# A change to a kernel

A Trainium2 kernel in Tile for eight cores. Each change is traced through the code before it is run; then its result is given, and at the end why.

## The inputs

From the reference program:

~~~python
kernel_name = 'mk_adj_ffn_d2_adj_r2_845830'
~~~

The reference program's inputs, by name, type and shape, before any split over the cores:

~~~text
x: bfloat16 [2048, 256]
adj: bfloat16 [2048, 2048]
L0_gnn_Wgcn1: bfloat16 [256, 256]
L0_gnn_bgcn1: bfloat16 [256]
L0_gnn_Wgcn12: bfloat16 [256, 256]
L0_gnn_bgcn12: bfloat16 [256]
L0_ffn_Wg: bfloat16 [256, 16]
L0_ffn_bg: bfloat16 [16]
L0_ffn_W1: bfloat16 [16, 256, 1024]
L0_ffn_b1: bfloat16 [16, 1024]
L0_ffn_W2: bfloat16 [16, 1024, 256]
L0_ffn_b2: bfloat16 [16, 256]
L0_ffn_gamma: bfloat16 [256]
L0_ffn_beta: bfloat16 [256]
L1_gnn_W: bfloat16 [256, 256]
L1_ffn_Wg: bfloat16 [256, 8]
L1_ffn_W1: bfloat16 [8, 256, 1024]
L1_ffn_b1: bfloat16 [8, 1024]
L1_ffn_W2: bfloat16 [8, 1024, 256]
L1_ffn_b2: bfloat16 [8, 256]
~~~

## The kernel

This version passes the check below. Parts that the changes do not touch are left out, as marked.

~~~python
from concourse import bass, mybir
from concourse.masks import make_identity
BF = mybir.dt.bfloat16
F32 = mybir.dt.float32
I32 = mybir.dt.int32
A = mybir.AluOpType
AF = mybir.ActivationFunctionType
ET = mybir.EngineType
G = [list(range(8))]
CORES = ("core_a", "core_b", "hbm")
EPS = 1e-5
LOW, HIGH = -3.0e38, 3.0e38
LAYERS = {
    "L0": (16, 2, [(0, 0, 80), (1, 0, 80)], 80),
    "L1": (8, 1, [(0, 0, 64), (0, 64, 64)], 128),
# ... lines 16 to 22 left out
def kernel(tc, ins, outs):
    nc = tc.nc
    with (
        tc.sbuf_pool(name="cst", bufs=1) as cst,
        tc.sbuf_pool(name="wk", bufs=2) as wk,
        tc.psum_pool(name="pmm", bufs=7) as pmm,
        tc.psum_pool(name="pwm", bufs=1) as pwm,
        tc.manual_schedule(engines={ET.PE, ET.DVE, ET.Activation, ET.SP}),
    ):
        def mm(shape, dt=F32):
            return pmm.tile(shape, dt, tag="mm", name="mm")
        def sb(shape, dt=F32, name=None):
            return cst.tile(shape, dt, name=name)
        x0 = sb([128, 2, 256], BF, "x0")
        nc.sync.dma_start(out=x0[:], in_=ins["x"].rearrange("(h p) d -> p h d", p=128))
        ad = [sb([128, 2, 512], BF, f"ad{c}") for c in range(4)]
        for c in range(4):
            nc.sync.dma_start(out=ad[c][:], in_=ins["adj"][:, c * 512:(c + 1) * 512].rearrange("(h p) j -> p h j", p=128))
        def wload(name):
            w = sb([128, 2, 256], BF, "w_" + name)
            nc.sync.dma_start(out=w[:], in_=ins[name].rearrange("(k p) d -> p k d", p=128))
            return w
        def bcast(name, n):
            t = sb([128, n], BF, "b_" + name)
            nc.sync.dma_start(out=t[:], in_=ins[name].rearrange("(o n) -> o n", o=1).broadcast_to([128, n]))
            return t
        wg1 = wload("L0_gnn_Wgcn1")
        gb1 = sb([1, 256], BF, "gb1")
        nc.sync.dma_start(out=gb1[:], in_=ins["L0_gnn_bgcn1"].rearrange("(o n) -> o n", o=1))
        wg2 = wload("L0_gnn_Wgcn12")
        gb2 = bcast("L0_gnn_bgcn12", 256)
        wgr = {}
        for L in LAYERS:
            E = LAYERS[L][0]
            wgr[L] = sb([128, 2, E], BF, "wg" + L)
# ... lines 58 to 61 left out
        for L, (E, el, _, _) in LAYERS.items():
            b1r[L] = sb([8 * el, 128], BF, "b1r" + L)
            for l in range(el):
                nc.sync.dma_start(out=b1r[L][8 * l:8 * l + 8, :],
                                  in_=ins[L + "_ffn_b1"][bass.ds(pid * el + l, 1), :].rearrange("e (m p) -> (e m) p", p=128))
            b2s[L] = sb([E, 256], BF, "b2" + L)
# ... lines 68 to 71 left out
        w1s = {L: sb([128, v[1], 2, 1024], BF, "w1" + L) for L, v in LAYERS.items()}
        w2s = {L: sb([128, v[1], 8, 256], BF, "w2" + L) for L, v in LAYERS.items()}
        def load_experts(L, after):
            el = LAYERS[L][1]
            w1, w2 = w1s[L], w2s[L]
            nc.gpsimd.tensor_copy(w1[0:1, 0, 0, 0:1], after[0:1, 0, 0:1])
            nc.sync.dma_start(out=w1[:], in_=ins[L + "_ffn_W1"][bass.ds(pid * el, el)].rearrange("e (k p) n -> p e k n", p=128))
            nc.sync.dma_start(out=w2[:], in_=ins[L + "_ffn_W2"][bass.ds(pid * el, el)].rearrange("e (m p) d -> p e m d", p=128))
        wz = sb([128, 512], BF, "wz")
        nc.vector.memset(wz[:], 1.0)
        ones = wz[:, :128]
        idb = sb([128, 128], BF, "idb")
        make_identity(nc, idb[:])
        mhalf = sb([128, 4], F32, "mhalf")
        nc.vector.memset(mhalf[:], -0.5)
        idf = sb([128, 128], F32, "idf")
        nc.vector.tensor_copy(idf[:], idb[:])
        cmean = sb([128, 128], F32, "cmean")
        nc.vector.memset(cmean[:], 1.0 / 256)
        tri = sb([128, 128], BF, "tri")
        nc.gpsimd.memset(tri[:], 1.0)
        nc.gpsimd.affine_select(out=tri[:], in_=tri[:], compare_op=A.is_ge, fill=0.0, base=0,
                                pattern=[[1, 128]], channel_multiplier=-1)
        lgs = {L: sb([128, 2, v[0] + 6], F32, "lg" + L) for L, v in LAYERS.items()}
        for L in LAYERS:
            nc.vector.memset(lgs[L][:], LOW)
        pw = pwm.tile([128, 512], F32, name="pw")
# ... lines 99 to 104 stand in the diff
            st = wk.tile([128, 2, 6], F32, name="st")
            mv = wk.tile([128, 2, 2], F32, name="mv" + tag)
            ve = wk.tile([128, 2], F32, name="ve")
            rs = wk.tile([128, 2], F32, name="rs" + tag)
            for h in range(2):
                nc.vector.bn_stats(st[:, h], srcs[h])
            for h in range(2):
                nc.vector.bn_aggr(mv[:, h], st[:, h])
            if epsv is None:
                nc.vector.tensor_scalar(ve[:], mv[:, :, 1], EPS, None, A.add)
            else:
                nc.vector.tensor_tensor(ve[:], mv[:, :, 1], epsv, A.add)
            rsq(rs[:], ve[:], 2)
# ... lines 118 to 124 stand in the diff
            pt = mm([128, 2, 256], BF)
            for kk in range(2):
                for h in range(2):
                    o = (g % 2) * 256 + kk * 128
                    nc.tensor.transpose(pt[:, kk, h * 128:(h + 1) * 128], ad[g // 2][:, h, o:o + 128], idb[:])
            if eng == "v":
                nc.vector.tensor_copy(AT[g][:], pt[:])
            else:
                nc.scalar.copy(AT[g][:], pt[:])
        def deg_group(g):
            for h in range(2):
                for kk in range(2):
                    nc.tensor.matmul(pd[:, h:h + 1], AT[g][:, kk, h * 128:(h + 1) * 128], ones[:, 0:1],
                                     start=g == 0 and kk == 0 and h == 0, stop=g == 7 and kk == 1, skip_group_check=True)
        mv, rs = stats([x0[:, 0], x0[:, 1]], None, "a")
        at_group(0, "s")
        at_group(1, "s")
# ... lines 142 to 176 stand in the diff
                                                       repeat="R p d -> S p R d") for h in range(2)]
                for h in range(2):
                    cc.wait_inc(cc.sems[h], incs[h], acquire=[sb_out[h][:]])
        def half_tiles(name, dt=F32):
            return [sb([128, 256], dt, f"{name}{h}") for h in range(2)]
        def ev_tiles(name):
            return [sb([128, 8, 256], BF, f"{name}{h}") for h in range(2)]
        wcs = {}
        for L in LAYERS:
# ... lines 186 to 240 stand in the diff
        load_experts("L0", ev1[1])
        ev2 = ev_tiles("ev2")
        send_ag("g2", h1, ev2)
        def rows_gate(L, pl, rows):
            pt = [mm([128, 2, 128]) for h in range(2)]
            rT = [wk.tile([128, 2, 128], F32, name=f"rT{h}") for h in range(2)]
            for h in range(2):
                for k in range(2):
                    nc.tensor.transpose(pt[h][:, k], rows[h][:, k * 128:(k + 1) * 128], idf[:])
            nc.scalar.copy(rT[0][:], pt[0][:])
            nc.vector.tensor_copy(rT[1][:], pt[1][:])
            for h in range(2):
                for k in range(2):
                    nc.tensor.matmul(pl[:, h], rT[h][:, k], wcs[L][:, k], start=h == 0 and k == 0, stop=False, skip_group_check=True)
        pz = [mm([128, 256]) for h in range(2)]
        pl = mm([128, 2, 16])
        for h in range(2):
            nc.tensor.matmul(pz[h][:], idf[:], xbs[h][:], start=True, stop=False, skip_group_check=True)
        pwc = mm([128, 2, 16])
        for k in range(2):
            for d in range(2):
                nc.tensor.matmul(pwc[:, k], w12T[:, d, k * 128:(k + 1) * 128], wcs["L0"][:, d], start=d == 0, stop=d == 1)
        rows_gate("L0", pl, xbs)
        wch = sb([128, 2, 16], BF, "wch")
        wcl = sb([128, 2, 16], BF, "wcl")
        nc.vector.tensor_copy(wch[:], pwc[:])
        nc.vector.tensor_tensor(wcl[:], pwc[:], wch[:], A.subtract)
        b1s = {}
        for L, (E, el, _, _) in LAYERS.items():
            pt = mm([128, 8 * el], BF)
            nc.tensor.transpose(pt[:], b1r[L][:], idb[:8 * el, :8 * el])
            b1s[L] = sb([128, 8 * el], F32, "b1" + L)
            nc.scalar.copy(b1s[L][:], pt[:])
        iot = {}
        for c0, cw in ((0, 80), (64, 64)):
            t = sb([128, cw, 8], BF, f"iota{c0}")
# ... lines 277 to 290 stand in the diff
                    for r in range(8):
                        nc.tensor.matmul(pa[dh][:], ev[p][:, r, dh * 128:(dh + 1) * 128], AT[r][:, p],
                                         start=p == 0 and r == 0 and own is None, stop=p == 1 and r == 7,
                                         skip_group_check=True)
            nc.scalar.copy(aT[0][:], pa[0][:])
            nc.vector.tensor_copy(aT[1][:], pa[1][:])
            return aT
        def select(L):
            E, el, units, cap = LAYERS[L]
            lg = lgs[L]
            m8 = wk.tile([128, 2, 8], F32, name="m8")
            mr = wk.tile([128, 2, E + 6], F32, name="mr" + L)
            mask = wk.tile([128, 2, E], BF, name="mask" + L)
            for h in range(2):
                nc.vector.max(m8[:, h], lg[:, h, :E])
            nc.vector.memset(m8[:, :, 2:8], LOW)
            for h in range(2):
                nc.vector.match_replace(mr[:, h], m8[:, h], lg[:, h], HIGH)
            nc.vector.tensor_tensor(mask[:], mr[:, :, :E], lg[:, :, :E], A.not_equal)
            pp = mm([128, 2, E])
# ... lines 311 to 320 stand in the diff
            for i, (l, c0, cw) in enumerate(units):
                Ps.append(wk.tile([128, 2, cw, 8], BF, name=f"P{i}", tag=f"P{i}", bufs=1))
                Xs.append(wk.tile([128, 8, 2, cw], BF, name=f"Xs{i}", tag=f"Xs{i}", bufs=1))
                Xr.append(sb([128, 8, 2, cw], BF, f"Xr{L}{i}"))
            with tc.collective(replica_groups=G, shared_outs=[t[:] for t in Xr], sems=nu) as cc:
# ... lines 326 to 333 stand in the diff
                    n = 0
                    for b in range(nb):
                        for k in range(2):
                            pxs = mm([128, cb, 8])
                            for h in range(2):
                                nc.tensor.matmul(pxs[:].rearrange("p c d -> p (c d)"), f[h][:, k * 128:(k + 1) * 128],
                                                 Ps[i][:, h, b * cb:(b + 1) * cb].rearrange("p c d -> p (c d)"),
                                                 start=h == 0, stop=h == 1)
                            src = pxs[:].rearrange("p c d -> p d c")
                            dst = Xs[i][:, :, k, b * cb:(b + 1) * cb]
                            if n == 3 or (i == 1 and n % 2 == 1):
                                nc.vector.tensor_copy(dst, src)
                            else:
                                nc.scalar.copy(dst, src)
                            n += 1
                    incs.append(cc.remote_dma_broadcast_einops(
                        Xr[i][:].rearrange("p r k c -> p r (k c)"), Xs[i][:].rearrange("p r k c -> p r (k c)"),
                        remote_sem=cc.sems[i], rearrange="R p S f -> S p R f"))
                for i in range(nu):
                    cc.wait_inc(cc.sems[i], incs[i], acquire=[Xr[i][:]])
            return Ps, Xr
        def gates(L, m8, mask, rs):
            E, el, units, cap = LAYERS[L]
            lg = lgs[L]
            nm = wk.tile([128, 2], F32, name="nm")
            ex = wk.tile([128, 2, E], F32, name="ex" + L)
            sm = wk.tile([128, 2], F32, name="sm")
            gt = wk.tile([128, 2, E], F32, name="gt" + L)
            if rs is None:
                nc.vector.tensor_scalar(nm[:], m8[:, :, 0], -1.0, None, A.mult)
            else:
                nc.vector.scalar_tensor_tensor(nm[:], m8[:, :, 0], -1.0, rs[:], A.mult, A.mult)
            for h in range(2):
                nc.scalar.activation(ex[:, h], lg[:, h, :E], AF.Exp, bias=nm[:, h:h + 1],
                                     scale=1.0 if rs is None else rs[:, h:h + 1], accum_out=sm[:, h:h + 1])
            rsm = wk.tile([128, 2], F32, name="rsm")
            nc.vector.reciprocal(rsm[:], sm[:])
            for h in range(2):
                nc.vector.scalar_tensor_tensor(gt[:, h], ex[:, h], rsm[:, h:h + 1], mask[:, h], A.mult, A.mult)
            gtb = wk.tile([128, 2, E], BF, name="gtb" + L)
            if L == "L1":
                dm = wk.tile([128, 1], F32, name="dm")
                nc.scalar.activation(dm[:], sm[:, 0:1], AF.Gelu)
                tv = wk.tile([128, 2], F32, name="tv")
                nc.vector.reduce_sum(tv[:], gt[:], axis=mybir.AxisListType.X)
                nc.vector.tensor_scalar(tv[:], tv[:], 1e-6, None, A.add)
                nc.vector.reciprocal(tv[:], tv[:])
                for h in range(2):
# ... lines 382 to 412 stand in the diff
                        for h in range(2):
                            nc.tensor.transpose(pt[:, k, h * 128:(h + 1) * 128], f[h][:, k * 128:(k + 1) * 128], idb[:])
                    nc.vector.tensor_copy(fT[:], pt[:])
                    br = ov.tile([8 * E, 128], BF, name="br", bufs=1)
                    nc.sync.dma_start(out=br[:], in_=ins[L + "_ffn_b1"].rearrange("e (m p) -> (e m) p", p=128))
                    pb = mm([128, 8 * E], BF)
                    nc.tensor.transpose(pb[:], br[:], idb[:8 * E, :8 * E])
                    ba = ov.tile([128, 8 * E], F32, name="ba", bufs=1)
                    nc.vector.tensor_copy(ba[:], pb[:])
                    for e in range(E):
                        we1 = ov.tile([128, 2, 1024], BF, name="we1")
                        we2 = ov.tile([128, 8, 256], BF, name="we2")
                        nc.sync.dma_start(out=we1[:], in_=ins[L + "_ffn_W1"][e].rearrange("(k p) n -> p k n", p=128))
                        nc.sync.dma_start(out=we2[:], in_=ins[L + "_ffn_W2"][e].rearrange("(m p) d -> p m d", p=128))
                        ht = ov.tile([128, 8, 256], BF, name="hto")
                        for m in range(8):
                            ps = mm([128, 256])
                            for k in range(2):
                                nc.tensor.matmul(ps[:], we1[:, k, m * 128:(m + 1) * 128], fT[:, k], start=k == 0, stop=k == 1)
                            nc.scalar.activation(ht[:, m], ps[:], act, bias=ba[:, e * 8 + m:e * 8 + m + 1])
                        for h in range(2):
                            py = mm([128, 256])
# ... lines 435 to 465 stand in the diff
                    for q in range(qn):
# ... lines 467 to 477 stand in the diff
                if i == nu - 1:
                    c = (nq + 1) // 2
                    pieces += [(i, 0, c), (i, c, nq)]
# ... lines 481 to 504 stand in the diff
                if j == len(pieces) - 1:
                    warm(2)
                for h in range(2):
                    for q in range(q0, q1):
# ... lines 509 to 515 stand in the diff
                                 skip_group_check=True)
        for dh in range(2):
            for h in range(2):
# ... lines 519 to 526 stand in the diff
        f0b = half_tiles("f0b", BF)
        m8, mask, pos, pp = select("L0")
        nc.vector.scalar_tensor_tensor(nmr[:], mv[:, :, 0], -1.0, rs[:], A.mult, A.mult)
# ... lines 530 to 549 stand in the diff
        vec = wk.tile([128, 2], F32, name="vec")
        st = wk.tile([128, 2, 6], F32, name="st")
        x2 = half_tiles("x2")
        x2t = half_tiles("x2t")
        h2 = half_tiles("h2", BF)
        def half_stats(src, mvx, vex, rsx, h):
            nc.vector.bn_stats(st[:, h], src)
# ... lines 557 to 564 stand in the diff
        rsd = wk.tile([128, 2], F32, name="rsd")
        ved = wk.tile([128, 2], F32, name="ved")
        st = wk.tile([128, 2, 6], F32, name="st")
# ... lines 568 to 573 stand in the diff
            nc.vector.tensor_tensor(sc[:, h:h + 1], rsd[:, h:h + 1], dis1[:, h:h + 1], A.mult)
            nc.vector.scalar_tensor_tensor(nb[:, h:h + 1], mvd[:, h, 0:1], -1.0, sc[:, h:h + 1], A.mult, A.mult)
            nc.scalar.activation(h2[h][:], x2[h][:], AF.Identity, scale=sc[:, h:h + 1], bias=nb[:, h:h + 1])
        ev3 = ev_tiles("ev3")
        send_ag("g3", h2, ev3)
        x2s = half_tiles("x2s")
        for h in range(2):
# ... lines 581 to 587 stand in the diff
            for j in range(2):
                nc.tensor.matmul(pzT[j][:], wgl[:, dh, j * 128:(j + 1) * 128], aT[dh][:], start=dh == 0, stop=dh == 1)
        for dh in range(2):
            for h in range(2):
                nc.tensor.matmul(pz[h][:], aT[dh][:, h * 128:(h + 1) * 128], wgl[:, dh], start=dh == 0, stop=dh == 1)
        rT = [wk.tile([128, 256], F32, name=f"rTz{j}") for j in range(2)]
        nc.scalar.activation(rT[0][:], pzT[0][:], AF.Relu)
        nc.vector.tensor_scalar(rT[1][:], pzT[1][:], 0.0, None, A.max)
        for j in range(2):
# ... lines 597 to 626 stand in the diff
        fin = ev_tiles("fin")
        send_ag("fin", x4, fin)
        for h in range(2):
            nc.sync.dma_start(out=outs[0].rearrange("(r h p) d -> h p r d", p=128, h=2)[h], in_=fin[h][:])
~~~

## The check

Each version is built for the chip and then run in the instruction-level simulator with its race detector on. The run must end, and the outputs must be finite and agree with the reference within bounds. A version can fail by a data race, a semaphore race, a deadlock, NaN or inf, wrong values, a read of memory that it has not written, or a refusal by the build. The simulator fills memory that was never written with NaN and refuses most reads of bytes that still belong to an earlier tile. Tile gives a tile its slot at its first write; tiles of one tag take their slots in the order in which the code first writes them, while other ready work may be reordered; a deadlock over slots is found when the kernel is built.

## Change 1, to the kernel above

~~~diff
--- before.py
+++ after.py
@@ -99,6 +99,9 @@
         def warm(n, cols=512):
             for _ in range(n):
                 nc.tensor.matmul(pw[:, :cols], ones, wz[:, :cols], start=True, stop=True)
+        def tick(col, n):
+            nc.tensor.matmul(pw[0:1, :16], col, idf[:, :16], start=True, stop=True)
+            warm(n)
         def rsq(out, in_, n):
             nc.gpsimd.tensor_tensor(out, in_, mhalf[:, :n], A.pow)
         def stats(srcs, epsv, tag):
@@ -118,7 +121,7 @@
             return mv, rs
         def norm(out, src, mv, rs, h):
             nc.vector.tensor_scalar(out, src, mv[:, h, 0:1], rs[:, h:h + 1], A.subtract, A.mult)
-        warm(8)
+        warm(6)
         AT = [sb([128, 2, 256], BF, f"AT{g}") for g in range(8)]
         pd = mm([128, 2])
         def at_group(g, eng):
@@ -142,35 +145,36 @@
         hx = sb([128, 2, 256], BF, "hx")
         for h in range(2):
             norm(hx[:, h], x0[:, h], mv, rs, h)
-        at_group(2, "s")
+        at_group(2, "v")
+        at_group(3, "s")
         phx = mm([128, 2, 256], BF)
         for k in range(2):
             for h in range(2):
                 nc.tensor.transpose(phx[:, k, h * 128:(h + 1) * 128], hx[:, h, k * 128:(k + 1) * 128], idb[:])
         hxT = sb([128, 2, 256], BF, "hxT")
         nc.vector.tensor_copy(hxT[:], phx[:])
+        at_group(4, "v")
         deg_group(0)
-        at_group(3, "s")
         deg_group(1)
-        at_group(4, "v")
+        at_group(5, "s")
         deg_group(2)
+        deg_group(3)
+        at_group(6, "v")
+        at_group(7, "v")
+        deg_group(4)
+        deg_group(5)
         pS = [mm([128, 256]) for h in range(2)]
         for h in range(2):
             for k in range(2):
                 nc.tensor.matmul(pS[h][:], hxT[:, k, h * 128:(h + 1) * 128], wg1[:, k], start=k == 0, stop=k == 1)
-        at_group(5, "s")
-        deg_group(3)
-        at_group(6, "v")
-        deg_group(4)
-        at_group(7, "s")
-        for g in (5, 6, 7):
-            deg_group(g)
+        deg_group(6)
+        deg_group(7)
         degs = sb([128, 2, 2], F32, "degs")
+        disb = sb([128, 2, 2], F32, "disb")
+        dis, dis1 = disb[:, 0], disb[:, 1]
         nc.vector.tensor_copy(degs[:, 0], pd[:])
+        rsq(dis, degs[:, 0], 2)
         nc.vector.tensor_scalar(degs[:, 1], pd[:], 1.0, None, A.add)
-        disb = sb([128, 2, 2], F32, "disb")
-        rsq(disb[:].rearrange("p a b -> p (a b)"), degs[:].rearrange("p a b -> p (a b)"), 4)
-        dis, dis1 = disb[:, 0], disb[:, 1]
         def send_ag(name, parts, sb_out):
             with tc.collective(replica_groups=G, shared_outs=[t[:] for t in sb_out], sems=2) as cc:
                 incs = [cc.remote_dma_broadcast_einops(sb_out[h][:], parts[h][:], remote_sem=cc.sems[h],
@@ -186,55 +190,55 @@
             E = LAYERS[L][0]
             wf = sb([128, 2, E], F32, "wgf" + L)
             nc.scalar.copy(wf[:], wgr[L][:])
-            wcs[L] = (wf, sb([128, 2, E], F32, "wgc" + L))
+            wc = sb([128, 2, E], F32, "wgc" + L)
+            pc = mm([128, E])
+            for k in range(2):
+                nc.tensor.matmul(pc[:], cmean[:], wf[:, k], start=k == 0, stop=k == 1)
+            nc.vector.tensor_tensor(wc[:], wf[:], pc[:].unsqueeze(1).broadcast_to([128, 2, E]), A.subtract)
+            wcs[L] = wc
+        rdeg = sb([128, 2], F32, "rdeg")
+        nc.vector.reciprocal(rdeg[:], degs[:, 0])
         s1 = half_tiles("s1", BF)
         nc.vector.tensor_scalar(s1[0][:], pS[0][:], dis[:, 0:1], None, A.mult)
         nc.scalar.activation(s1[1][:], pS[1][:], AF.Copy, scale=dis[:, 1:2])
         ev1 = ev_tiles("ev1")
         send_ag("g1", s1, ev1)
-        rdeg = sb([128, 2], F32, "rdeg")
-        nc.vector.reciprocal(rdeg[:], degs[:, 0])
-        sdeg = sb([128, 2, 2], F32, "sdeg")
-        nc.vector.tensor_tensor(sdeg[:], degs[:], disb[:], A.mult)
-        pr = mm([1, 256])
-        for h in range(2):
-            nc.tensor.transpose(pr[:, h * 128:(h + 1) * 128], sdeg[:, 0, h:h + 1], idf[:])
-        sdh = sb([1, 256], BF, "sdh")
-        sdl = sb([1, 256], BF, "sdl")
-        nc.vector.tensor_copy(sdh[:], pr[:])
-        nc.vector.tensor_tensor(sdl[:], pr[:], sdh[:], A.subtract)
-        pz1 = [mm([128, 256]) for h in range(2)]
-        for h in range(2):
-            hs = slice(h * 128, (h + 1) * 128)
-            nc.tensor.matmul(pz1[h][:], sdh[:, hs], gb1[:], start=True, stop=False, skip_group_check=True)
-            nc.tensor.matmul(pz1[h][:], sdl[:, hs], gb1[:], start=False, stop=False, skip_group_check=True)
-        epd = sb([128, 2, 2], F32, "epd")
-        nc.vector.tensor_scalar(epd[:], degs[:], EPS, None, A.mult)
-        xbs = half_tiles("xbs")
-        for h in range(2):
-            nc.vector.tensor_tensor(xbs[h][:], x0[:, h], gb2[:], A.add)
-        for h in range(2):
-            nc.vector.tensor_scalar(xbs[h][:], xbs[h][:], sdeg[:, 0, h:h + 1], None, A.mult)
-        for L in LAYERS:
-            E = LAYERS[L][0]
-            wf, wc = wcs[L]
-            pc = mm([128, E])
-            for k in range(2):
-                nc.tensor.matmul(pc[:], cmean[:], wf[:, k], start=k == 0, stop=k == 1)
-            nc.vector.tensor_tensor(wc[:], wf[:], pc[:].unsqueeze(1).broadcast_to([128, 2, E]), A.subtract)
-        wcs = {L: v[1] for L, v in wcs.items()}
         pwt = mm([128, 2, 256], BF)
         for k in range(2):
             for d in range(2):
                 nc.tensor.transpose(pwt[:, d, k * 128:(k + 1) * 128], wg2[:, k, d * 128:(d + 1) * 128], idb[:])
         w12T = sb([128, 2, 256], F32, "w12T")
         nc.scalar.copy(w12T[:], pwt[:])
-        warm(3)
+        warm(10)
+        rsq(dis1, degs[:, 1], 2)
+        sdeg = sb([128, 2, 2], F32, "sdeg")
+        nc.vector.tensor_tensor(sdeg[:, 0], degs[:, 0], dis, A.mult)
+        pr = mm([1, 256])
+        for h in range(2):
+            nc.tensor.transpose(pr[:, h * 128:(h + 1) * 128], sdeg[:, 0, h:h + 1], idf[:])
+        sdh = sb([1, 256], BF, "sdh")
+        sdl = sb([1, 256], BF, "sdl")
+        nc.vector.tensor_copy(sdh[:], pr[:])
+        nc.vector.tensor_tensor(sdl[:], pr[:], sdh[:], A.subtract)
+        epd = sb([128, 2, 2], F32, "epd")
+        nc.vector.tensor_scalar(epd[:], degs[:], EPS, None, A.mult)
+        xbs = half_tiles("xbs")
+        for h in range(2):
+            nc.vector.tensor_tensor(xbs[h][:], x0[:, h], gb2[:], A.add)
+        for h in range(2):
+            nc.vector.tensor_scalar(xbs[h][:], xbs[h][:], sdeg[:, 0, h:h + 1], None, A.mult)
+        nc.vector.tensor_tensor(sdeg[:, 1], degs[:, 1], dis1, A.mult)
+        pz1 = [mm([128, 256]) for h in range(2)]
         for p in range(2):
             for r in range(8):
                 for h in range(2):
                     nc.tensor.matmul(pz1[h][:], AT[r][:, p, h * 128:(h + 1) * 128], ev1[p][:, r],
-                                     start=False, stop=p == 1 and r == 7, skip_group_check=True)
+                                     start=p == 0 and r == 0, stop=p == 1 and r == 7, skip_group_check=True)
+            if p == 0:
+                for h in range(2):
+                    hs = slice(h * 128, (h + 1) * 128)
+                    for sd in (sdh, sdl):
+                        nc.tensor.matmul(pz1[h][:], sd[:, hs], gb1[:], start=False, stop=False, skip_group_check=True)
         h1 = half_tiles("h1", BF)
         nc.scalar.activation(h1[0][:], pz1[0][:], AF.Relu, scale=rdeg[:, 0:1])
         nc.vector.tensor_scalar(h1[1][:], pz1[1][:], rdeg[:, 1:2], 0.0, A.mult, A.max)
@@ -277,14 +281,14 @@
             nc.gpsimd.iota(t[:], pattern=[[1, cw], [0, 8]], base=1 + c0, channel_multiplier=0,
                            allow_small_or_imprecise_dtypes=True)
             iot[c0] = t
-        def agg_T(ev, own):
+        def agg_T(ev, own, fill):
             pa = [mm([128, 256]) for d in range(2)]
             if own is not None:
                 for dh in range(2):
                     for h in range(2):
                         nc.tensor.matmul(pa[dh][:, h * 128:(h + 1) * 128], own[h][:, dh * 128:(dh + 1) * 128], idb[:],
                                          start=h == 0, stop=False, skip_group_check=True)
-            warm(3)
+            warm(fill)
             aT = [wk.tile([128, 256], BF, name=f"aT{d}") for d in range(2)]
             for p in range(2):
                 for dh in range(2):
@@ -311,10 +315,11 @@
             nc.tensor.matmul(pp[:, 0], tri[:], mask[:, 0], start=True, stop=True)
             nc.tensor.matmul(pp[:, 1], ones, mask[:, 0], start=True, stop=False)
             nc.tensor.matmul(pp[:, 1], tri[:], mask[:, 1], start=False, stop=True)
-            pos = wk.tile([128, 2, E], BF, name="pos" + L)
-            nc.vector.tensor_tensor(pos[:], pp[:], mask[:], A.mult)
+            pos = wk.tile([128, 2, el, 8], BF, name="pos" + L)
+            nc.vector.tensor_tensor(pos[:], pp[:].rearrange("p h (d l) -> p h l d", l=el),
+                                    mask[:].rearrange("p h (d l) -> p h l d", l=el), A.mult)
             return m8, mask, pos, pp
-        def dispatch(L, pos, f):
+        def dispatch(L, pos, f, mid):
             E, el, units, cap = LAYERS[L]
             nu = len(units)
             Ps, Xr, Xs = [], [], []
@@ -326,8 +331,9 @@
                 incs = []
                 for i, (l, c0, cw) in enumerate(units):
                     for h in range(2):
-                        pv = pos[:, h].rearrange("p (d l) -> p l d", l=el)[:, l]
+                        pv = pos[:, h, l]
                         nc.vector.tensor_tensor(Ps[i][:, h], iot[c0][:, :cw], pv.unsqueeze(1).broadcast_to([128, cw, 8]), A.is_equal)
+                mid()
                 for i, (l, c0, cw) in enumerate(units):
                     nb = 2 if cw * 8 > 512 else 1
                     cb = cw // nb
@@ -382,31 +388,38 @@
                     nc.vector.tensor_scalar(gtb[:, h], gt[:, h], tv[:, h:h + 1], None, A.mult)
             else:
                 nc.vector.tensor_copy(gtb[:], gt[:])
+            return gtb
+        def gates_T(L, gtb):
+            E = LAYERS[L][0]
             pgt = mm([E, 256], BF)
             for h in range(2):
                 nc.tensor.transpose(pgt[:, h * 128:(h + 1) * 128], gtb[:, h], idb[:])
             gT = wk.tile([E, 256], BF, name="gT" + L)
             nc.scalar.copy(gT[:], pgt[:])
-            return gtb, gT
+            return gT
         def gated_selection(L, Ps, gtb):
             E, el, units, cap = LAYERS[L]
-            Pg = []
+            Pg, parts = [], []
             for i, (l, c0, cw) in enumerate(units):
                 nq = cw // 16
                 pg = wk.tile([128, 2, nq, 8, 16], BF, name=f"Pg{i}", tag=f"Pg{i}", bufs=1)
                 for h in range(2):
-                    src = Ps[i][:, h].rearrange("p (q a) r -> p q r a", a=16)
-                    gsrc = gtb[:, h].rearrange("p (r l) -> p l r", l=el)[:, l].unsqueeze(1).unsqueeze(3).broadcast_to([128, nq, 8, 16])
-                    nc.vector.tensor_tensor(pg[:, h], src, gsrc, A.mult)
+                    def part(i=i, l=l, h=h, nq=nq, pg=pg):
+                        src = Ps[i][:, h].rearrange("p (q a) r -> p q r a", a=16)
+                        gsrc = gtb[:, h].rearrange("p (r l) -> p l r", l=el)[:, l].unsqueeze(1).unsqueeze(3).broadcast_to([128, nq, 8, 16])
+                        nc.vector.tensor_tensor(pg[:, h], src, gsrc, A.mult)
+                    parts.append(part)
                 Pg.append(pg)
-            return Pg
+            return Pg, parts
         def overflow(L, cnt, pos, gtb, f, res, act):
             E, el, units, cap = LAYERS[L]
             n = nc.values_load(cnt[127:128, 0:1].bitcast(I32), min_val=0, max_val=float_bits(512.0))
             with tc.If(n > float_bits(cap + 0.5)):
                 with tc.sbuf_pool(name="ov" + L, bufs=1) as ov:
                     over = ov.tile([128, 2, E], F32, name="over", bufs=1)
-                    nc.vector.scalar_tensor_tensor(over[:], pos[:], cap + 0.5, gtb[:], A.is_gt, A.mult)
+                    for h in range(2):
+                        nc.vector.scalar_tensor_tensor(over[:, h].rearrange("p (d l) -> p l d", l=el), pos[:, h], cap + 0.5,
+                                                       gtb[:, h].rearrange("p (d l) -> p l d", l=el), A.is_gt, A.mult)
                     fT = ov.tile([128, 2, 256], BF, name="fT", bufs=1)
                     pt = mm([128, 2, 256], BF)
                     for k in range(2):
@@ -435,31 +448,33 @@
                             for m in range(8):
                                 nc.tensor.matmul(py[:], ht[:, m, h * 128:(h + 1) * 128], we2[:, m], start=m == 0, stop=m == 7)
                             nc.vector.scalar_tensor_tensor(res[h][:], py[:], over[:, h, e:e + 1], res[h][:], A.mult, A.add)
-        def experts(L, Xr, Pg, gT, res, act):
+        def experts(L, Xr, Pg, parts, gT, res, act):
             E, el, units, cap = LAYERS[L]
             nu = len(units)
             w1, w2, b1, b2 = w1s[L], w2s[L], b1s[L], b2s[L]
+            parts = list(parts)
             hts, GTs = [], []
-            for i, (l, c0, cw) in enumerate(units):
+            def ffn1(i, m):
+                l, c0, cw = units[i]
                 nq = cw // 16
                 nsh = 2 if cw * 8 > 512 else 1
                 sw = 8 // nsh
-                ht = wk.tile([128, 8, nq, 8, 16], BF, name="ht", tag="ht", bufs=2)
-                hts.append(ht)
-                for m in range(8):
-                    bb = b1[:, l * 8 + m:l * 8 + m + 1]
-                    for sh in range(nsh):
-                        ps = mm([128, nq, sw, 16])
-                        for k in range(2):
-                            rhs = Xr[i][:, sw * sh:sw * (sh + 1), k].rearrange("p s (q a) -> p q s a", a=16)
-                            nc.tensor.matmul(ps[:], w1[:, l, k, m * 128:(m + 1) * 128], rhs, start=k == 0, stop=k == 1)
-                        dst = ht[:, m, :, sw * sh:sw * (sh + 1)]
-                        if act == AF.Gelu or sh == 0:
-                            nc.scalar.activation(dst, ps[:], act, bias=bb)
-                        else:
-                            nc.vector.tensor_scalar(dst, ps[:], bb, 0.0, A.add, A.max)
-                gtt = wk.tile([128, nq, 256], BF, name=f"GT{i}", tag=f"GT{i}", bufs=1)
-                GTs.append(gtt)
+                bb = b1[:, l * 8 + m:l * 8 + m + 1]
+                fill = bool(parts) and m % 2 == 1
+                for sh in range(nsh):
+                    ps = mm([128, nq, sw, 16])
+                    for k in range(2):
+                        rhs = Xr[i][:, sw * sh:sw * (sh + 1), k].rearrange("p s (q a) -> p q s a", a=16)
+                        nc.tensor.matmul(ps[:], w1[:, l, k, m * 128:(m + 1) * 128], rhs, start=k == 0, stop=k == 1)
+                    dst = hts[i][:, m, :, sw * sh:sw * (sh + 1)]
+                    if act == AF.Gelu or sh == 0 or fill:
+                        nc.scalar.activation(dst, ps[:], act, bias=bb)
+                    else:
+                        nc.vector.tensor_scalar(dst, ps[:], bb, 0.0, A.add, A.max)
+                if fill:
+                    parts.pop(0)()
+            def transpose_gates(i):
+                nq = units[i][2] // 16
                 for q0 in range(0, nq, 4):
                     qn = min(4, nq - q0)
                     pg = mm([128, qn, 256], BF)
@@ -467,11 +482,11 @@
                         for h in range(2):
                             nc.tensor.transpose(pg[:, q, h * 128:(h + 1) * 128],
                                                 Pg[i][:, h, q0 + q].rearrange("p r a -> p (r a)"), idb[:])
-                    nc.vector.tensor_copy(gtt[:, q0:q0 + qn], pg[:])
-            po = [mm([128, 256]) for h in range(2)]
-            for h in range(2):
-                nc.tensor.matmul(po[h][:], idf[:], res[h][:], start=True, stop=False, skip_group_check=True)
-                nc.tensor.matmul(po[h][:], gT[:, h * 128:(h + 1) * 128], b2[:], start=False, stop=False, skip_group_check=True)
+                    nc.vector.tensor_copy(GTs[i][:, q0:q0 + qn], pg[:])
+            for i, (l, c0, cw) in enumerate(units):
+                nq = cw // 16
+                hts.append(wk.tile([128, 8, nq, 8, 16], BF, name="ht", tag="ht", bufs=2))
+                GTs.append(wk.tile([128, nq, 256], BF, name=f"GT{i}", tag=f"GT{i}", bufs=1))
             pieces = []
             for i, (l, c0, cw) in enumerate(units):
                 nq = cw // 16
@@ -481,24 +496,55 @@
                 else:
                     pieces.append((i, 0, nq))
             Yr = [sb([128, q1 - q0, 256], BF, f"Yr{L}{j}") for j, (i, q0, q1) in enumerate(pieces)]
+            Ys = [wk.tile([128, q1 - q0, 256], BF, name=f"Ys{j}", tag=f"Ys{j}", bufs=1) for j, (i, q0, q1) in enumerate(pieces)]
+            count = [0]
+            def ffn2(j, q):
+                i, q0, q1 = pieces[j]
+                l = units[i][0]
+                py = mm([128, 256])
+                for m in range(8):
+                    nc.tensor.matmul(py[:], hts[i][:, m, q].rearrange("p s a -> p (s a)"), w2[:, l, m], start=m == 0, stop=m == 7)
+                if count[0] % 2 == 0 or act == AF.Gelu and i == 0:
+                    nc.vector.tensor_copy(Ys[j][:, q - q0], py[:])
+                else:
+                    nc.scalar.copy(Ys[j][:, q - q0], py[:])
+                count[0] += 1
+            for m in range(8):
+                ffn1(0, m)
+            while parts:
+                parts.pop(0)()
+            po = [mm([128, 256]) for h in range(2)]
             with tc.collective(replica_groups=G, shared_outs=[t[:] for t in Yr], sems=len(pieces)) as cc:
                 incs = []
-                n = 0
-                for j, (i, q0, q1) in enumerate(pieces):
-                    l = units[i][0]
-                    ys = wk.tile([128, q1 - q0, 256], BF, name=f"Ys{j}", tag=f"Ys{j}", bufs=1)
-                    for q in range(q0, q1):
-                        py = mm([128, 256])
-                        for m in range(8):
-                            nc.tensor.matmul(py[:], hts[i][:, m, q].rearrange("p s a -> p (s a)"), w2[:, l, m],
-                                             start=m == 0, stop=m == 7)
-                        if n % 2 == 0:
-                            nc.vector.tensor_copy(ys[:, q - q0], py[:])
-                        else:
-                            nc.scalar.copy(ys[:, q - q0], py[:])
-                        n += 1
-                    incs.append(cc.remote_dma_broadcast_einops(Yr[j][:], ys[:], remote_sem=cc.sems[j],
+                def send(j):
+                    incs.append(cc.remote_dma_broadcast_einops(Yr[j][:], Ys[j][:], remote_sem=cc.sems[j],
                                                                rearrange="R (S a) q d -> S (R a) q d"))
+                nq0 = units[0][2] // 16
+                if act == AF.Gelu:
+                    transpose_gates(0)
+                    for m in range(8):
+                        ffn1(1, m)
+                        if m >= 2 and m % 2 == 0:
+                            ffn2(0, m // 2 - 1)
+                    transpose_gates(1)
+                    ffn2(0, nq0 - 1)
+                    send(0)
+                else:
+                    for m in range(8):
+                        ffn1(1, m)
+                        if m == 1:
+                            transpose_gates(0)
+                    transpose_gates(1)
+                    for q in range(nq0):
+                        ffn2(0, q)
+                    send(0)
+                for h in range(2):
+                    nc.tensor.matmul(po[h][:], idf[:], res[h][:], start=True, stop=False, skip_group_check=True)
+                    nc.tensor.matmul(po[h][:], gT[:, h * 128:(h + 1) * 128], b2[:], start=False, stop=False, skip_group_check=True)
+                for j in range(1, len(pieces)):
+                    for q in range(*pieces[j][1:]):
+                        ffn2(j, q)
+                    send(j)
                 for j in range(len(pieces)):
                     cc.wait_inc(cc.sems[j], incs[j], acquire=[Yr[j][:]])
             for j, (i, q0, q1) in enumerate(pieces):
@@ -509,7 +555,7 @@
                         nc.tensor.matmul(po[h][:], GTs[i][:, q, h * 128:(h + 1) * 128], Yr[j][:, q - q0], start=False,
                                          stop=j == len(pieces) - 1 and q == q1 - 1, skip_group_check=True)
             return po
-        aT = agg_T(ev2, None)
+        aT = agg_T(ev2, None, 5)
         for dh in range(2):
             for h in range(2):
                 nc.tensor.matmul(pz[h][:], aT[dh][:, h * 128:(h + 1) * 128], wg2[:, dh], start=False, stop=dh == 1,
@@ -519,8 +565,9 @@
                 for w in (wch, wcl):
                     nc.tensor.matmul(pl[:, h], aT[dh][:, h * 128:(h + 1) * 128], w[:, dh], start=False,
                                      stop=dh == 1 and w is wcl, skip_group_check=True)
-        warm(4)
+        warm(6)
         mv, rs = stats([pz[0][:], pz[1][:]], epd[:, 0], "b")
+        tick(rs[:, 0:1], 6)
         for h in range(2):
             nc.vector.scalar_tensor_tensor(lgs["L0"][:, h, :16], pl[:, h], rs[:, h:h + 1], bg[:], A.mult, A.add)
         nmr = wk.tile([128, 2], F32, name="nmr")
@@ -530,20 +577,24 @@
         for h in range(2):
             nc.scalar.activation(f0b[h][:], pz[h][:], AF.Identity, scale=rs[:, h:h + 1], bias=nmr[:, h:h + 1])
         warm(4)
-        Ps, Xr = dispatch("L0", pos, f0b)
+        cnt = wk.tile([128, 1], F32, name="cnt")
         f0 = half_tiles("f0")
+        got = []
+        def mid():
+            nc.vector.reduce_max(cnt[:], pp[:, 1], axis=mybir.AxisListType.X)
+            got.append(gates("L0", m8, mask, None))
+        Ps, Xr = dispatch("L0", pos, f0b, mid)
+        gtb = got[0]
         for h in range(2):
             nc.scalar.activation(f0[h][:], pz[h][:], AF.Identity, scale=rs[:, h:h + 1], bias=nmr[:, h:h + 1])
-        gtb, gT = gates("L0", m8, mask, None)
-        cnt = wk.tile([128, 1], F32, name="cnt")
-        nc.vector.reduce_max(cnt[:], pp[:, 1], axis=mybir.AxisListType.X)
+        warm(6)
+        gT = gates_T("L0", gtb)
+        overflow("L0", cnt, pos, gtb, f0b, f0, AF.Relu)
         x1b = half_tiles("x1b")
         for h in range(2):
             nc.vector.scalar_tensor_tensor(x1b[h][:], pz[h][:], dis[:, h:h + 1], bet[:], A.mult, A.add)
-        Pg = gated_selection("L0", Ps, gtb)
-        warm(4)
-        overflow("L0", cnt, pos, gtb, f0b, f0, AF.Relu)
-        po = experts("L0", Xr, Pg, gT, f0, AF.Relu)
+        Pg, parts = gated_selection("L0", Ps, gtb)
+        po = experts("L0", Xr, Pg, parts, gT, f0, AF.Relu)
         load_experts("L1", ev2[1])
         mvc = wk.tile([128, 2, 2], F32, name="mvc")
         rsc = wk.tile([128, 2], F32, name="rsc")
@@ -557,8 +608,10 @@
             nc.vector.bn_aggr(mvx[:, h], st[:, h])
             nc.vector.tensor_scalar(vex[:, h:h + 1], mvx[:, h, 1:2], EPS, None, A.add)
             rsq(rsx[:, h:h + 1], vex[:, h:h + 1], 1)
+        warm(5)
         for h in range(2):
             half_stats(po[h][:], mvc, vec, rsc, h)
+        tick(vec[:, 1:2], 5)
         for h in range(2):
             nc.vector.scalar_tensor_tensor(x2t[h][:], po[h][:], mvc[:, h, 0:1], gam[:], A.subtract, A.mult)
         mvd = wk.tile([128, 2, 2], F32, name="mvd")
@@ -568,6 +621,7 @@
         for h in range(2):
             nc.vector.scalar_tensor_tensor(x2[h][:], x2t[h][:], rsc[:, h:h + 1], x1b[h][:], A.mult, A.add)
             half_stats(x2[h][:], mvd, ved, rsd, h)
+            tick(ved[:, h:h + 1], 5)
         sc = wk.tile([128, 2], F32, name="sc")
         nb = wk.tile([128, 2], F32, name="nb")
         for h in range(2):
@@ -581,7 +635,7 @@
             nc.vector.tensor_scalar(x2s[h][:], x2[h][:], sdeg[:, 1, h:h + 1], None, A.mult)
         pl = mm([128, 2, 8])
         rows_gate("L1", pl, x2s)
-        aT = agg_T(ev3, h2)
+        aT = agg_T(ev3, h2, 4)
         pzT = [mm([128, 256]) for j in range(2)]
         pz = [mm([128, 256]) for h in range(2)]
         for dh in range(2):
@@ -597,30 +651,34 @@
             for h in range(2):
                 nc.tensor.matmul(pl[:, h], rT[j][:, h * 128:(h + 1) * 128], wcs["L1"][:, j], start=False, stop=j == 1,
                                  skip_group_check=True)
-        warm(3)
+        warm(4)
         u3 = half_tiles("u3")
-        nc.vector.scalar_tensor_tensor(u3[0][:], pz[0][:], 0.0, x2s[0][:], A.max, A.add)
+        for h in range(2):
+            nc.vector.scalar_tensor_tensor(u3[h][:], pz[h][:], 0.0, x2s[h][:], A.max, A.add)
+        mv, rs = stats([u3[0][:], u3[1][:]], epd[:, 1], "e")
         nc.vector.tensor_copy(lgs["L1"][:, :, :8], pl[:])
         m8, mask, pos, pp = select("L1")
-        nc.vector.scalar_tensor_tensor(u3[1][:], pz[1][:], 0.0, x2s[1][:], A.max, A.add)
-        mv, rs = stats([u3[0][:], u3[1][:]], epd[:, 1], "e")
         f1b = half_tiles("f1b", BF)
         nmr = wk.tile([128, 2], F32, name="nmr")
         nc.vector.scalar_tensor_tensor(nmr[:], mv[:, :, 0], -1.0, rs[:], A.mult, A.mult)
         for h in range(2):
             nc.scalar.activation(f1b[h][:], u3[h][:], AF.Identity, scale=rs[:, h:h + 1], bias=nmr[:, h:h + 1])
-        warm(3)
-        Ps, Xr = dispatch("L1", pos, f1b)
+        warm(5)
+        cnt = wk.tile([128, 1], F32, name="cnt")
         x3 = half_tiles("x3")
+        got = []
+        def mid():
+            nc.vector.reduce_max(cnt[:], pp[:, 1], axis=mybir.AxisListType.X)
+            got.append(gates("L1", m8, mask, rs))
+        Ps, Xr = dispatch("L1", pos, f1b, mid)
+        gtb = got[0]
         for h in range(2):
             nc.scalar.activation(x3[h][:], u3[h][:], AF.Copy, scale=dis1[:, h:h + 1])
-        gtb, gT = gates("L1", m8, mask, rs)
-        cnt = wk.tile([128, 1], F32, name="cnt")
-        nc.vector.reduce_max(cnt[:], pp[:, 1], axis=mybir.AxisListType.X)
-        Pg = gated_selection("L1", Ps, gtb)
-        warm(4)
+        warm(8)
+        gT = gates_T("L1", gtb)
         overflow("L1", cnt, pos, gtb, f1b, x3, AF.Gelu)
-        po = experts("L1", Xr, Pg, gT, x3, AF.Gelu)
+        Pg, parts = gated_selection("L1", Ps, gtb)
+        po = experts("L1", Xr, Pg, parts, gT, x3, AF.Gelu)
         x4 = half_tiles("x4", BF)
         nc.vector.tensor_copy(x4[0][:], po[0][:])
         nc.scalar.copy(x4[1][:], po[1][:])
~~~

### Trace

Step 1. Hunks in order.
- `tick` is added: an fp32 matmul into `pw[0:1, :16]` (pool `pwm`, one bank), then `warm`. The first `warm` goes from 8 to 6.
- The `at_group`/`deg_group` order changes (tag `mm`, 7 banks, and `pd`). `rsq` is split into `dis` and `dis1`.
- The `pc`/`wc` work moves ahead of `s1`, `rdeg` moves, and `sdeg[:, 1]` is written late.
- `pz1` is started by the ev1 matmuls, with the bias rows added after `p == 0`.
- `agg_T` gains `fill`. `pos` becomes `[128, 2, el, 8]`. `dispatch` gains `mid`.
- `gates_T` is split off, `gated_selection` returns closures, and `over` is written per half.
- `experts` is reordered: `ht`, `GT`, `Ys`, `Yr`, `po`, `pieces`.
- Callers change: ticks, `cnt`, `x1b` after `overflow`, and `u3`/`stats` before `select` in L1.

Step 2. Is `tick` legal, and are its bytes written? The operands are `col` [128,1] fp32 and `idf[:, :16]` fp32, giving a 1x16 fp32 output. `rs[:, 0:1]` is written by `rsq(rs[:], ve[:], 2)` inside `stats`. `vec[:, 1:2]` is written in `half_stats` for h=1, and `ved[:, h:h + 1]` just before its tick. `idf` is copied early. Only PE writes `pw` and no printed line reads it; matmuls complete in program order. It is harmless.

Step 3. First phase, banks. The PE order is AT0, AT1, AT2, AT3, phx, AT4, deg0. `pd` is created first but takes its slot at deg0, as the seventh `mm` tile in this stretch. ACT copies groups 0, 1, 3 and 5. DVE runs stats, norm, AT2, hxT, AT4, AT6 and AT7. Each copy needs only earlier transposes, and none needs a later PE instruction. DVE's norms wait on GpSimd's power, which waits on DVE's earlier `ve`; no cycle forms.

Does every deg group see its AT? deg3 follows at_group(3), deg5 follows at_group(5), and deg 6 and 7 follow both. The `pd` flags: g=0, h=0, kk=0 starts and clears the bank's bits. Column 1 first lands at h=1, kk=0 with its bit clear, so it overwrites; later groups add. `pS` and the AT tiles are separate `mm` tiles, so they do not disturb those bits. The Trainium skill's PSUM page confirms that bits are cleared over one bank and the written quadrants only.

Step 4. Degrees. `nc.vector.tensor_copy(degs[:, 0], pd[:])` precedes `rsq(dis, degs[:, 0], 2)`, with both operands [128,2] in SBUF, which suits GpSimd. `degs[:, 1]` is written before `rsq(dis1, degs[:, 1], 2)`. Who reads `dis1` first? `nc.vector.tensor_tensor(sdeg[:, 1], degs[:, 1], dis1, A.mult)`, later in the code. `epd` reads `degs`, complete by then. `xbs` uses `sdeg[:, 0]`, already written. `sdeg[:, 1]` is next used for `x2s`.

Could `dis1` sit behind the g1 collective on GpSimd and stall the peers? The g1 payload is `s1`, which needs only `dis` and `pS`. Sending does not depend on `dis1`, so a delay would end when the peers send.

Step 5. `wcs`. `pc` needs `cmean` and `wf`; `pS` holds two banks and `pd` at most one meanwhile. `wcs[L] = wc` is now a tile directly, and the uses `wcs[L][:, k]` and `wcs["L0"][:, d]` agree with that. The old unpacking line is removed along with its loop.

Step 6. `pz1`. At p=0, r=0 each half starts over all 256 columns. At r=7 of p=0 the sum stays open, then sdh and sdl rows (K=1) times `gb1` are added with `start=False`. p=1 adds eight more and stops at r=7. `pr` is transposed on PE before these, and `sdh`/`sdl` come from DVE out of `pr`. The sum has the same terms as before. The two halves have separate banks, so neither start clears the other.

Step 7. `pos`. For L0, E=16 and el=2, so `(d l)` has d=8 and l=2. The output [128,2,2,8] matches the rearranged `pp` (PSUM) and `mask` (SBUF). Only one tensor input is in PSUM. Three free dimensions are also what the gate product `pg[:, h]` uses. `pos[:, h, l]` is [128,8], the same values as the old view. In `overflow`, `over[:, h]` viewed as `p l d` matches `pos[:, h]` and the equally viewed `gtb`, and both halves are written. L1 has el=1 and degenerates cleanly.

Step 8. `mid`. Does it read before writes? `cnt` is created before the call and written from `pp[:, 1]`, which `select` wrote. `gates` uses `m8`, `mask`, `lgs` and, in L1, `rs` from stats "e"; all precede it. `pp` holds one bank through `mid`, and `pz` holds two in L0, leaving four for `pxs`. PE's first `pxs` matmuls do not have to complete before `mid`, and `mid` needs no PE result after `pp`. Nothing waits in a ring. `gtb = got[0]` is taken after the call; `gates_T` transposes it into a fresh bank.

Step 9. `overflow` and `x1b`. `pz` of L0 now stays live across the If, two banks. The inside uses transient `pt`, `pb`, `ps` and `py`, and five banks remain. `f0` is complete from ACT, and `res[h]` is modified there before `po` reads it. Part of the body is left out, but the changed lines do not touch that part.

Step 10. `experts`, parts. Four closures exist (two units by two halves), with `i, l, h, nq, pg` bound as defaults, so late binding does not bite. `ffn1(0, m)` pops at m=1, 3, 5 and 7, and `while parts` finds none left. All `Pg` writes thus precede the first `transpose_gates`. In L0, `fill` sends the sh=1 half to ACT Relu with the same bias, giving equal values.

Step 11. `experts`, second stage. In L0 nq=5; pieces are (0,0,5), (1,0,3), (1,3,5). `ffn1(1, 0..7)` runs with `transpose_gates(0)` at m=1, then gates 1, then q=0..4 and send(0). In L1 nq=4; pieces are (0,0,4), (1,0,2), (1,2,4). m=2, 4, 6 give q=0, 1, 2, then `ffn2(0, nq0 - 1)` gives q=3 and send(0). Every `Ys0` column is written before its send. The remaining loop covers j=1 and 2, so `incs` has three entries in order.

Slots: `ht` has bufs=2 for two units. In L1 their first writes wait for L0's `ffn2` reads, earlier on PE. `GT` and `Ys` (bufs=1) reuse bytes whose readers precede them. `po` is created early but first written after send(0), so it holds two of seven banks with five left for `py`. `pg` is 4*256*2 = 2048 bytes, exactly a bank.

Step 12. Does `po` keep its sum? `idf` times `res` starts each half, `gT` times `b2` adds, and the Yr products add later with `start=False`. No transpose or other group shares those banks while they are live.

Step 13. L1 tail. `pl` 1, `pa` 2, `pzT` 2 and `pz` 2 make at most 7 of 7, and `pa` leaves after the `aT` copies. DVE now does `u3` and stats before `lgs`; PE's `pl` matmuls wait on `rT[1]`, which is earlier on DVE. `pp` gets a slot once `pzT` is drained. No wait points forward.

Step 14. Weighing. No fault was found. The riskiest new access is `Pg` being filled lazily while the gate transposes read it; `while parts: parts.pop(0)()` closes it. A residual risk is compute placed inside the collective block, though `dispatch` already does that. The forecast is that the version passes.

Verdict before the run: it passes the check (chance of passing: 87 in 100).

### Result

The version deadlocked.

~~~text
concourse.bass_interp.DeadlockException: Deadlock detected!
Tile mm_663 (needed by I-655, BassTileConditionalBlock from kernel.py::417) is waiting for a slot of tag 'mm' (without tag= or offset=, a tile's tag is its name) of pool 'pmm' (bufs=7); only 2 of that tag's slots are held (by mm_418, mm_419), but this control-flow block can't start until as many are free as its body uses.
If the tiles on a line above must be live at the same time, raise bufs= for their tag or give some of them another tag.
Core 0, ins I-1590, InstTensorScalarPtr from kernel.py::595 deadlocked waiting for instruction I-655, BassTileConditionalBlock from kernel.py::417 to start in instruction I-1590
Core 0, ins I-1591, InstTensorScalarPtr from kernel.py::595 deadlocked waiting for instruction I-1590, InstTensorScalarPtr from kernel.py::595 to start in instruction I-1591
Core 0, ins I-1605, InstMatmult from kernel.py::468 deadlocked waiting for instruction I-1578, InstMatmult from kernel.py::449 to start in instruction I-1605
Core 0, ins I-1605, InstMatmult from kernel.py::468 deadlocked waiting for instruction I-655, BassTileConditionalBlock from kernel.py::417 to start in instruction I-1605
Core 0, ins I-1606, InstMatmult from kernel.py::468 deadlocked waiting for instruction I-1578, InstMatmult from kernel.py::449 to start in instruction I-1606
Core 0, ins I-1606, InstMatmult from kernel.py::468 deadlocked waiting for instruction I-1605, InstMatmult from kernel.py::468 to start in instruction I-1606
Core 0, ins I-1607, InstActivation from kernel.py::471 deadlocked waiting for instruction I-1606, InstMatmult from kernel.py::468 to complete in instruction I-1607
Core 0, ins I-1607, InstActivation from kernel.py::471 deadlocked waiting for instruction I-1578, InstMatmult from kernel.py::449 to start in instruction I-1607
Core 0, ins I-1607, InstActivation from kernel.py::471 deadlocked waiting for instruction I-655, BassTileConditionalBlock from kernel.py::417 to start in instruction I-1607
[cut]
~~~

## Trying a fix

The message says that `mm_663`, needed by the block at line 417 (`with tc.If`), waits for `mm` slots: only two of seven are held, by `mm_418` and `mm_419`, yet the block needs as many free as its body uses. So five free slots are too few. The two holders are the L0 `pz` halves. Change 1 moved `overflow("L0", ...)` ahead of the `x1b` loop, whose reads at line 595 are the last of `pz`. I-1590 waits for I-655 to start, while I-655 waits for the slots that I-1590 and I-1591 would free: a cycle. The waits at 468 and 471 follow from it; the rest is cut. Step 9 counted the body's tiles one by one. A repair must read `pz` for the last time before the block. L1 already does: `x3` comes from `u3` in SBUF.

~~~diff
--- before.py
+++ after.py
@@ -590,8 +590,8 @@
         warm(6)
         gT = gates_T("L0", gtb)
+        x1b = half_tiles("x1b")
+        for h in range(2):
+            nc.vector.scalar_tensor_tensor(x1b[h][:], pz[h][:], dis[:, h:h + 1], bet[:], A.mult, A.add)
         overflow("L0", cnt, pos, gtb, f0b, f0, AF.Relu)
-        x1b = half_tiles("x1b")
-        for h in range(2):
-            nc.vector.scalar_tensor_tensor(x1b[h][:], pz[h][:], dis[:, h:h + 1], bet[:], A.mult, A.add)
         Pg, parts = gated_selection("L0", Ps, gtb)
         po = experts("L0", Xr, Pg, parts, gT, f0, AF.Relu)
~~~

With the `x1b` loop first, both `pz` banks are released before the block, as `pp`, `pl` and `pgt` already are by their copies or reductions, so all seven `mm` slots can be free. The loop needs only `pz`, `dis` and `bet`, all earlier, and no tile is added. `po` takes its slots later. The remaining risk is a second fault in the reordered `experts`, which the deadlock may have hidden; its slot counts stay within seven. Chance of passing: 88 in 100.

The patched version passed the check.

The run confirms that moving the `x1b` loop suffices; it was not run on a chip. The patch cures the fault and gives up only `x1b`'s place behind the block. The body's exact slot need stays unprinted. The cause's "Step 9 counted the body's tiles one by one" is false: step 9 counted none. The forecast's "copies or reductions" misses `pl`, whose last reader is the `scalar_tensor_tensor` into `lgs["L0"]`. The cause's "A repair must read `pz` for the last time before the block" is too strong: the message also offers another tag, which was not tried.

## Why change 1 failed

The rule comes from the message: a control-flow block whose body uses none of the tiles held, as here, starts only once as many slots of a tag are free as its body uses, however the body would reuse them. Here `pmm` has `bufs=7`. The body of `overflow` makes one `pt`, one `pb` and, for each of 16 experts, 8 `ps` and 2 `py`: 162 `mm` tiles. These tiles share the tag's seven slots, so the count of 162 is not the need. The need is more than 5, since five free slots were too few, and at most 7, since the patched version passes. Before the change, the `x1b` loop stood ahead of the block and so released L0's `pz`.

On a chip. The build stops while the instructions are being ordered, so no program exists and nothing reaches a chip.

The trace in hindsight. Step 9 went wrong. It saw that "`pz` of L0 now stays live across the If, two banks" and then closed with "five banks remain". It let the body's transient tiles rotate through whatever was free, as in straight-line code, and did not ask what the block needs before it starts. Its remark that part of the body is left out is also false: the kernel and the diff together print all of `overflow`.

The printed code had the pieces: `bufs=7`, two live `pz` tiles, many allocations of one tag inside `tc.If`, and the removed lines, which show `x1b` computed before `overflow`. The patched version goes back to that order and keeps the rest of the change.

Step 14 inherits the error by reporting no fault and ranking the gate closures as the riskiest access. The bank counts in steps 3, 8 and 11 hold on recount, but they do not cover the start of the block.

To carry over. When a change moves the last read of a tile, in PSUM as here or in SBUF, past a Tile control-flow block whose body allocates from the same tag, and that read cannot be reordered ahead of the block (here `tc.manual_schedule` fixes the order), add the slots held across the block by tiles that its body does not use, as `pz` here, to the slots its body uses, which are never more than `bufs` however many tiles it makes, and compare the sum with `bufs`. Reuse inside the body does not make a partly free pool enough to start it.
